# A change to a kernel

A Trainium2 kernel in raw Bass for eight cores. Each change is traced through the code before it is run; then its result is given, and at the end why.

## The inputs

From the reference program:

~~~python
kernel_name = 'mk_seq_postln_d1_jaxref_1024_6e1247'
def setup_inputs(seed: int = 0):
    np.random.seed(seed)
    _w = jnp.asarray
    def _L0_attn_setup():
        import jax, jax.numpy as jnp
        import numpy as np
        B, L, D = (4, 2048, 1024)
        S = 4096
        DV = 1024
        key = jax.random.key(seed)
        k1, k2, k3 = jax.random.split(key, 3)
        return {'inputs': jax.random.normal(k1, (B, L, D), dtype=jnp.float32), 'key_param_tokens': jax.random.normal(k2, (S, D), dtype=jnp.float32), 'value_param_tokens': jax.random.normal(k3, (S, DV), dtype=jnp.float32)}
    _L0_attn_in = _L0_attn_setup()
    def _L0_ffn_setup():
        import jax, jax.numpy as jnp
        import numpy as np
        B, S, D_MODEL, D_HIDDEN = (4, 2048, 1024, 4096)
        def act_quant(x):
            scale = 127.0 / jnp.clip(jnp.max(jnp.abs(x), axis=-1, keepdims=True), 1e-05)
            return jnp.clip(jnp.round(x * scale), -128, 127) / scale
        def weight_quant(w):
            scale = 1.0 / jnp.clip(jnp.mean(jnp.abs(w)), 1e-05)
            return jnp.clip(jnp.round(w * scale), -1, 1) / scale
        def bit_linear(x, w):
            xq = x + jax.lax.stop_gradient(act_quant(x) - x)
            wq = w + jax.lax.stop_gradient(weight_quant(w) - w)
            return jnp.einsum('bsd,hd->bsh', xq, wq)
        def depthwise_conv1d(x_bcl, w, b):
            y = jax.lax.conv_general_dilated(x_bcl, w, window_strides=(1,), padding=[(1, 1)], dimension_numbers=('NCH', 'OIH', 'NCH'), feature_group_count=x_bcl.shape[1])
            return y + b[None, :, None]
        key = jax.random.key(seed)
        ks = jax.random.split(key, 5)
        lim1 = 1.0 / np.sqrt(D_MODEL)
        lim2 = 1.0 / np.sqrt(D_HIDDEN)
        limc = 1.0 / np.sqrt(3.0)
        return {'x': jax.random.normal(ks[0], (B, S, D_MODEL), dtype=jnp.float32), 'w1': jax.random.uniform(ks[1], (D_HIDDEN, D_MODEL), jnp.float32, -lim1, lim1), 'conv_w': jax.random.uniform(ks[2], (D_HIDDEN, 1, 3), jnp.float32, -limc, limc), 'conv_b': jax.random.uniform(ks[3], (D_HIDDEN,), jnp.float32, -limc, limc), 'w2': jax.random.uniform(ks[4], (D_MODEL, D_HIDDEN), jnp.float32, -lim2, lim2)}
    _L0_ffn_in = _L0_ffn_setup()
    _d = {
        "L0_attn_inputs": _L0_attn_in["inputs"],
        "L0_attn_key_param_tokens": _L0_attn_in["key_param_tokens"],
        "L0_attn_value_param_tokens": _L0_attn_in["value_param_tokens"],
        "L0_ffn_w1": _L0_ffn_in["w1"],
        "L0_ffn_conv_w": _L0_ffn_in["conv_w"],
        "L0_ffn_conv_b": _L0_ffn_in["conv_b"],
        "L0_ffn_w2": _L0_ffn_in["w2"],
    }
    _x0 = _d["L0_attn_inputs"]
    _d["L0_attn_inputs"] = jax.random.normal(jax.random.fold_in(jax.random.key(seed), 1), (16, 2048, 1024), dtype=_x0.dtype)
    del _x0
    return _d
~~~

## The kernel

This version passes the check below. Parts that the changes do not touch are left out, as marked.

~~~python
import contextlib
import numpy as np
import concourse.bass as bass
import concourse.mybir as mybir
from concourse.ap import AP
from concourse.bass_utils import run_bass_kernel_spmd
F32 = mybir.dt.float32
BF16 = mybir.dt.bfloat16
I32 = mybir.dt.int32
I16 = mybir.dt.int16
I8 = mybir.dt.int8
F8 = mybir.dt.float8e4
# ... lines 13 to 17 left out
def W(*items):
    out = []
    for it in items:
        if it is None:
            continue
        if isinstance(it, tuple) and it and all(
                sub is None or isinstance(sub, tuple) for sub in it):
            for sub in it:
                if sub is not None and sub[1] > 0:
                    out.append(sub)
            continue
        s, v = it
        if v > 0:
            out.append((s, v))
    return tuple(out)
TRUNCATE_AT = None
class Sched:
# ... lines 35 to 43 left out
    def cur(self, sem):
        return (sem, self.cnt.get(sem, 0))
# ... lines 46 to 56 left out
    def barrier(self):
        f = W(*[(s, v) for s, v in self.cnt.items()])
        for e in ENGINES:
            self.streams[e].append((f, None, None, self.seq))
        self.seq += 1
# ... lines 62 to 85 left out
def build_core(D=1024, S=4096, H=4096, L=2048, Bc=2):
    TA = 512
    T = Bc * L
    d8, s32, h32 = D // 128, S // 128, H // 128
    nA = T // TA
    nT = TA // 128
    nW = T // TA
    nWq = L // TA
    sqrtS = float(np.float32(np.sqrt(S)))
    ndh = max(1, D // 512)
    dw = D // ndh
    nbn = max(1, D // 512)
    UW = 512
    NWT = 4
    nKc, nVc = 16, 16
    kc_w = S // nKc
# ... lines 102 to 106 left out
    xT_in = nc.dram_tensor("xT", [nA, 128, d8 * TA], F32, kind="ExternalInput").ap()
    kT_in = nc.dram_tensor("kT", [nKc, 128, d8 * kc_w], F32, kind="ExternalInput").ap()
    v_in = nc.dram_tensor("v", [128, s32 * D], F32, kind="ExternalInput").ap()
    w1T_in = nc.dram_tensor("w1T", [D, H], F32, kind="ExternalInput").ap()
    w2T_in = nc.dram_tensor("w2T", [H, D], F32, kind="ExternalInput").ap()
    cwb_in = nc.dram_tensor("cwb", [H, 4], F32, kind="ExternalInput").ap()
    out_hbm = nc.dram_tensor("out", [T, D], F32, kind="ExternalOutput").ap()
    y_sc = nc.dram_tensor("y_sc", [T, D], F32, kind="Internal").ap()
    yqT_sc = nc.dram_tensor("yqT_sc", [D, T], BF16, kind="Internal").ap()
    w1T_sc = nc.dram_tensor("w1T_sc", [D, H], F8, kind="Internal").ap()
# ... lines 117 to 123 stand in the diff
                 + [f"qs{i}" for i in range(2)] + [f"ql{i}" for i in range(2)]
                 + [f"qo{i}" for i in range(2)])
    sems = {s: outer.enter_context(nc.semaphore(s)) for s in sem_names}
    sc = Sched()
    O = sc.op
    pA = outer.enter_context(nc.psum_tensor("pA", [128, 2048], F32))
    pB = outer.enter_context(nc.psum_tensor("pB", [128, 1536], F32))
    pC = pB[:, 1024:1536]
    pDf = outer.enter_context(nc.psum_tensor("pD", [128, 512], F32))
    pD = pDf.bitcast(BF16)
    identb = sbuf("identb", [128, 128], BF16)
    identf = sbuf("identf", [128, 128], F32)
    ones_c = sbuf("ones_c", [128, 1], F32)
    ones_sq = sbuf("ones_sq", [128, 128], F32)
    ry_all = sbuf("ry_all", [128, T // 128], F32)
    R1 = sbuf("R1", [128, 16384], F32)
    R2 = sbuf("R2", [128, 16384], F32)
    R3 = sbuf("R3", [128, 8192], F32)
    mhalf = sbuf("mhalf", [128, 4], F32)
    cwb_sb = sbuf("cwb_sb", [128, h32 * 4], F32)
    wtot = sbuf("wtot", [128, 2], F32)
    wsc = sbuf("wsc", [128, 2], F32)
    mwv = sbuf("mwv", [128, 2], F32)
    m2s_col = sbuf("m2s_col", [128, 1], F32)
    def ident_init(g, buf):
# ... lines 149 to 182 stand in the diff
            W(last["xT"]), "qxT", 16)
    last = {k: None for k in ("xT", "mm1", "pC", "pD", "acc", "rl2", "y", "yqT", "ry", "mm2")}
    pA_free = [None] * 4
    pB_free = [None] * 2
    sq_free = [None] * 2
# ... lines 188 to 193 stand in the diff
        k_ok.append(O("gpsimd", lambda g, c=c: g.dma_start(
            out=KT[:, d8 * kc_w * c:d8 * kc_w * (c + 1)], in_=kT_in[c]),
            (), f"qk{c}", 16))
    O("gpsimd", lambda g: g.memset(identb[:], 0.0), (), "gp")
    O("gpsimd", lambda g: ident_init(g, identb), W(sc.cur("gp")), "gp")
    O("gpsimd", lambda g: g.memset(identf[:], 0.0), (), "gp")
    O("gpsimd", lambda g: ident_init(g, identf), W(sc.cur("gp")), "gp")
    for buf, val in ((ones_c, 1.0), (ones_sq, 1.0), (mhalf, -0.5)):
        O("gpsimd", lambda g, b=buf, v=val: g.memset(b[:], v), (), "gp")
    consts_ok = sc.cur("gp")
# ... lines 204 to 211 left out
    cwb_ok = sc.cur("qc")
# ... lines 213 to 221 left out
    wst = {"ld": 0, "n": 0, "free": [None] * NWT, "qfree": [None] * 2, "scale_ok": None}
    w_ld = {}
    def issue_wload():
# ... lines 225 to 228 left out
        src, _, r, cc, _ = units[u % nU]
# ... lines 230 to 265 left out
    def tern_unit(u):
        b, qb = u % NWT, u % 2
        _, dst, r, cc, col = units[u - nU]
# ... lines 269 to 279 left out
    means = list(range(nU))
    terns = list(range(nU, 2 * nU))
    def wstep(n, on_act=False):
        for _ in range(n):
            if means:
                mean_unit(means.pop(0), on_act)
                if not means:
                    mean_finalize()
            elif terns:
                tern_unit(terns.pop(0))
    def emit_yq(n, q_ok):
        b = n % 2
        for j in range(d8):
            O("tensor", lambda t, j=j, b=b: t.transpose(
                pD[:, 128 * j:128 * (j + 1)],
                yqb[b][:, 128 * j:128 * (j + 1)], identb[:]),
                W(q_ok, last["pD"], consts_ok) if j == 0 else (),
                "pe" if j == d8 - 1 else None)
        yqb_free[b] = sc.cur("pe")
        O("vector", lambda v, b=b: v.tensor_copy(yqT_sb[:], pD[:]),
          W(sc.cur("pe"), yqTs_free[0]), "ve")
        last["pD"] = sc.cur("ve")
        yqTs_free[0] = O("gpsimd", lambda s, n=n, b=b: s.dma_start(
# ... lines 303 to 309 stand in the diff
    for _ in range(NWT):
        issue_wload()
    def kcol(ss, j):
        return d8 * kc_w * (128 * ss // kc_w) + kc_w * j + (128 * ss) % kc_w
    pend_yq = []
    later = []
    def ln1(n, tt, zb, ps, banks, mm_ok, rl2_ok):
        t = {}
        def evac():
# ... lines 319 to 329 left out
        def aggr():
# ... lines 331 to 333 left out
            t["mv"] = sc.cur("ve")
            t["rstd"] = O("gpsimd", lambda g: g.tensor_tensor(
                rstd[:], ve1[:], mhalf[:, 0:1], ALU.pow),
                W(sc.cur("ve"), consts_ok), "gp")
        def norm():
            O("vector", lambda v: v.tensor_scalar(
                z[zb][:], z[zb][:], mv[:, 0:1], rstd[:], ALU.subtract, ALU.mult),
                W(t["rstd"], t["z"], t["mv"]), "ve")
            t["y"] = sc.cur("ve")
# ... lines 343 to 348 stand in the diff
        def scales():
            O("vector", lambda v: v.tensor_scalar(am[:, 0:1], am[:, 0:1], 1e-5, None, ALU.max),
              W(sc.cur("ve")), "ve")
            am_ok = sc.cur("ve")
            O("vector", lambda v: v.reciprocal(am[:, 1:2], am[:, 0:1]), W(am_ok), "ve")
            O("vector", lambda v: v.tensor_scalar(
                ry_all[:, n:n + 1], am[:, 0:1], 1.0 / 127.0, None, ALU.mult),
                W(am_ok), "ve")
            O("vector", lambda v: v.tensor_scalar(am[:, 1:2], am[:, 1:2], 127.0, None, ALU.mult),
# ... lines 358 to 374 left out
    def row_norms():
        for c in range(nT):
            O("tensor", lambda t, c=c: t.matmul(
                pC[:, c:c + 1], acc[:, 128 * c:128 * (c + 1)], ones_c[:],
                start=True, stop=True),
                W(acc_ok, last["pC"], consts_ok) if c == 0 else (),
                "pe" if c == nT - 1 else None)
        last["acc"] = sc.cur("pe")
        O("vector", lambda v: v.tensor_scalar(
            rl2a[:], pC[:, 0:nT], 1.0 / S, None, ALU.mult),
            W(sc.cur("pe"), last["rl2"]), "ve")
        last["pC"] = sc.cur("ve")
        last["rl2"] = O("gpsimd", lambda g: g.tensor_tensor(
# ... lines 388 to 644 stand in the diff
        hb, cb2 = c % 3, c % 3
        O("scalar", lambda s: s.activation(
            ca[cb2][:], htr[hb][:, 0:TA], AF.Identity,
            scale=cwb_sb[:, 4 * c:4 * c + 1], bias=cwb_sb[:, 4 * c + 3:4 * c + 4]),
            W(D1_tok[c], cwb_ok, ca_free[cb2]), "ac")
        a1 = sc.cur("ac")
        if all_vector(c):
            return a1, a1
        O("scalar", lambda s: s.activation(
# ... lines 654 to 662 left out
    def add_taps(c, a1, a2):
        hb, cb2 = c % 3, c % 3
# ... lines 665 to 676 left out
        htr_free[hb] = (d2, a2)
# ... lines 678 to 684 left out
    silu_tok = {}
    def silu(w, c0, nc_):
        edge = hc[:].rearrange("p (c t e) -> p c t e", e=2, t=TA)[
            :, c0 // 2:(c0 + nc_) // 2, 0:TA:TA - 1, :]
        eng, sem = ("vector", "ve") if all_vector(c0 + nc_ - 1) else ("gpsimd", "gp")
        e_ok = O(eng, lambda g: g.tensor_tensor(
            edge, corr_w[:, w, c0 // 2:(c0 + nc_) // 2, :, :], edge, ALU.add),
            W(add_tok[c0 + nc_ - 2], add_tok[c0 + nc_ - 1], hl_ok[c0 + nc_ - 1]), sem)
        silu_tok[c0 + nc_] = O("scalar", lambda s: s.activation(
            hc[:, TA * c0:TA * (c0 + nc_)], hc[:, TA * c0:TA * (c0 + nc_)], AF.Silu),
            W(e_ok), "ac")
    def part_max(c0, nc_, t0, t1, dst):
# ... lines 697 to 703 stand in the diff
    def finals_b(w, red_ok):
# ... lines 705 to 716 stand in the diff
        O("vector", lambda v: v.reciprocal(s24[:], am4[:]), W(am_ok), "ve")
# ... lines 718 to 730 stand in the diff
        hw = TA // 2
        o = hw * half
        src = hcp[:, NG // 2 * g:NG // 2 * (g + 1), :, o:o + hw]
        dst = hq[:].rearrange("p (c t) -> p c t", c=h32)[:, NG * g:NG * (g + 1), o:o + hw]
        O("vector", lambda v, k=k, src=src, o=o: v.tensor_tensor(
            qi[k][:].rearrange("p (c e t) -> p c e t", c=NG // 2, e=2), src,
            pDf[:, o:o + hw].unsqueeze(1).unsqueeze(1).to_broadcast([128, NG // 2, 2, hw]),
            ALU.mult),
            W(s2_ok[w], qi_free[k]), "ve")
        d5 = sc.cur("ve")
# ... lines 741 to 747 stand in the diff
        hq_ok[(w, half, g)] = qi_free[k]
    due = []
    def mm4(w, tt, k):
        pr = tt % 2
        half = tt // 2
        for h in range(ndh):
            O("tensor", lambda t, k=k, h=h, tt=tt, pr=pr: t.matmul(
                pA[:, 1024 * pr + 512 * h:1024 * pr + 512 * (h + 1)],
# ... lines 756 to 763 stand in the diff
                fr[f"hq{half}"] = sc.cur("pe")
            due.extend(ln2(w, tt, sc.cur("pe")))
    def ln2(w, tt, mm_ok):
        n = nT * w + tt
        pr, yb = tt % 2, n % 2
        t = {}
        def evac():
# ... lines 771 to 777 stand in the diff
                O("vector", lambda v, bb=bb: v.bn_stats(
                    bst[:, 6 * bb:6 * (bb + 1)], yw[yb][:, 512 * bb:512 * (bb + 1)]),
                    W(ev), "ve")
        def aggr():
            O("vector", lambda v: v.bn_aggr(mvb[:], bst[:]), W(sc.cur("ve")), "ve")
            t["mv"] = sc.cur("ve")
            O("vector", lambda v: v.tensor_scalar(veb[:], mvb[:, 1:2], 1e-5, None, ALU.add),
              W(t["mv"]), "ve")
            t["rs"] = O("gpsimd", lambda g: g.tensor_tensor(
                rsb[:], veb[:], mhalf[:, 0:1], ALU.pow), W(sc.cur("ve"), fr["rsb"]), "gp")
        def norm():
# ... lines 789 to 796 left out
                out=out_hbm[128 * n:128 * (n + 1), :], in_=yw[yb][:]), W(o_ok), f"qo{yb}", 16)
            if n + 2 < nW * nT:
                load_y(n + 2)
        return [evac, stats, aggr, norm]
    def step_due(n=1):
        for _ in range(n):
            if due:
                due.pop(0)()
    def take(mm, n):
# ... lines 806 to 811 stand in the diff
        if w + 1 == nW:
            take(mm, 8)
            for g in halves:
                quant(w, 1, g)
                take(mm, 8)
                step_due()
            while mm:
                take(mm, 8)
                step_due()
# ... lines 821 to 831 stand in the diff
            m3(w1, c)
            if len(prev) == 2:
                add_taps(*prev.pop(0))
# ... lines 835 to 853 stand in the diff
        add_taps(*prev.pop(0))
        silu(w1, 30, 2)
        if w1 + 1 < nW:
            load_window(w1 + 1)
        step_due()
        part_max(24, 4, 0, TA, pm)
        join_max()
        take(mm, 20)
# ... lines 862 to 868 left out
        d_ok = finals_b(w1, max_ok)
# ... lines 870 to 892 left out
def kernel(L0_attn_inputs, L0_attn_key_param_tokens, L0_attn_value_param_tokens,
# ... lines 894 to 897 left out
    w1 = np.asarray(L0_ffn_w1, dtype=np.float32)
    w2 = np.asarray(L0_ffn_w2, dtype=np.float32)
    S, D = k.shape
# ... lines 901 to 908 left out
    B, L, D = x.shape
# ... lines 910 to 925 left out
~~~

## The check

Each version is built for the chip and then run in the instruction-level simulator with its race detector on. The run must end, and the outputs must be finite and agree with the reference within bounds. A version can fail by a data race, a semaphore race, a deadlock, NaN or inf, wrong values, a read of memory that it has not written, or a refusal by the build. The simulator fills memory that was never written with NaN and refuses most reads of bytes that still belong to an earlier tile.

## Change 1, to the kernel above

~~~diff
--- before.py
+++ after.py
@@ -117,7 +117,7 @@
     w2T_sc = nc.dram_tensor("w2T_sc", [H, D], F8, kind="Internal").ap()
     outer = contextlib.ExitStack()
     sbuf = lambda name, shape, dt=F32: outer.enter_context(nc.sbuf_tensor(name, shape, dt))
-    sem_names = (["pe", "ve", "ac", "gp", "qc", "qxT", "qw1", "qw2", "qt", "qh"]
+    sem_names = (["pe", "ve", "ac", "gp", "qc", "qxT", "qw1", "qw1b", "qw2", "qt", "qh"]
                  + [f"qk{i}" for i in range(nKc)] + [f"qv{i}" for i in range(nVc)]
                  + [f"qx{i}" for i in range(3)] + [f"qy{i}" for i in range(3)]
                  + [f"qq{i}" for i in range(2)] + [f"qg{i}" for i in range(NWT)]
@@ -149,34 +149,61 @@
         return g.affine_select(out=buf[:], in_=buf[:], compare_op=ALU.not_equal,
                                fill=1.0, base=0, pattern=[[-1, 128]],
                                channel_multiplier=1)
-    pa = contextlib.ExitStack()
-    asb = lambda name, shape, dt=F32: pa.enter_context(nc.sbuf_tensor(name, shape, dt))
     KT = R1.bitcast(BF16)
     W8 = R1.bitcast(F8)
     W1T = W8[:, 0:d8 * H]
     W2T = W8[:, d8 * H:d8 * H + h32 * D]
     V_sb = R2.bitcast(BF16)
     g_sb = R3.bitcast(BF16)
-    xT_sb = asb("xT_sb", [128, d8 * TA], BF16)
-    z = [asb(f"z{i}", [128, D], F32) for i in range(3)]
-    qtmp = asb("qtmp", [128, D // 2], F32)
-    yqb = [asb(f"yqb{i}", [128, D], BF16) for i in range(2)]
-    yqT_sb = asb("yqT_sb", [128, D], BF16)
-    sq = [asb(f"sq{i}", [128, TA], F32) for i in range(2)]
-    acc = asb("acc", [128, TA], F32)
-    wtmp = [asb(f"wtmp{i}", [128, UW], F32) for i in range(NWT)]
-    wqi = asb("wqi", [128, UW], I16)
-    wqb = [asb(f"wqb{i}", [128, UW], F8) for i in range(2)]
     nU1 = (d8 * H) // UW
     nU2 = (h32 * D) // UW
-    wsum = asb("wsum", [128, nU1 + nU2], F32)
-    rl2 = asb("rl2", [128, nT], F32)
-    rl2a = asb("rl2a", [128, nT], F32)
-    bnst = asb("bnst", [128, nbn * 6], F32)
-    mv = asb("mv", [128, 2], F32)
-    ve1 = asb("ve1", [128, 1], F32)
-    rstd = asb("rstd", [128, 1], F32)
-    am = asb("am", [128, 2], F32)
+    nH = 2 * (nW - 1)
+    xT_sb = sbuf("xT_sb", [128, d8 * TA], BF16)
+    X = sbuf("X", [128, 4224], F32)
+    Z = sbuf("Z", [128, 5120], F32)
+    Xh, X8 = X.bitcast(I16), X.bitcast(F8)
+    Zb, Z8 = Z.bitcast(BF16), Z.bitcast(I8)
+    sq = [X[:, TA * i:TA * (i + 1)] for i in range(2)]
+    acc = X[:, 1024:1536]
+    wtmp = [X[:, 1536 + UW * i:1536 + UW * (i + 1)] for i in range(NWT)]
+    wqi = Xh[:, 2 * 3584:2 * 3584 + UW]
+    wqb = [X8[:, 4 * 3840 + UW * i:4 * 3840 + UW * (i + 1)] for i in range(2)]
+    wsum = X[:, 4096:4096 + nU1 + nU2]
+    z = [Z[:, D * i:D * (i + 1)] for i in range(3)]
+    qtmp = Z[:, 3072:3584]
+    yqb = [Zb[:, 2 * 3584 + D * i:2 * 3584 + D * (i + 1)] for i in range(2)]
+    yqT_sb = Zb[:, 2 * 4608:2 * 4608 + D]
+    yqTw = xT_sb
+    htr = [X[:, (TA + 2) * i:(TA + 2) * (i + 1)] for i in range(3)]
+    ca = [X[:, 1544 + TA * i:1544 + TA * (i + 1)] for i in range(3)]
+    corr = X[:, 3080:3080 + nW * h32 * 2]
+    S_sb = [X[:, 3592:3592 + TA], Z[:, 4608:5120]]
+    bord = X[:, 4104:4104 + 8 * nH]
+    yw = [Z[:, D * i:D * (i + 1)] for i in range(2)]
+    qi = [Z8[:, 4 * 2048 + 2048 * i:4 * 2048 + 2048 * (i + 1)] for i in range(2)]
+    runmax = Z[:, 3072:3584]
+    pm = Z[:, 3584:4096]
+    ct = Z[:, 4096:4608]
+    diag = pm
+    yqh = sbuf("yqh", [128, d8 * nH], BF16)
+    Sh = sbuf("Sh", [128, nH], F32)
+    shd = sbuf("shd", [128, nH], F32)
+    ryw = sbuf("ryw", [128, T // 128], F32)
+    am4 = sbuf("am4", [128, nT], F32)
+    s24 = sbuf("s24", [128, nT], F32)
+    rh2 = [sbuf(f"rh2{i}", [128, nT], F32) for i in range(2)]
+    bst = sbuf("bst", [128, 12], F32)
+    mvb = sbuf("mvb", [128, 2], F32)
+    veb = sbuf("veb", [128, 1], F32)
+    rsb = sbuf("rsb", [128, 1], F32)
+    nmr = sbuf("nmr", [128, 1], F32)
+    rl2 = sbuf("rl2", [128, nT], F32)
+    rl2a = sbuf("rl2a", [128, nT], F32)
+    bnst = sbuf("bnst", [128, nbn * 6], F32)
+    mv = sbuf("mv", [128, 2], F32)
+    ve1 = sbuf("ve1", [128, 1], F32)
+    rstd = sbuf("rstd", [128, 1], F32)
+    am = sbuf("am", [128, 2], F32)
     def load_xT(i):
         return O("gpsimd", lambda g, i=i: g.dma_start(
             out=xT_sb[:], in_=xT_in[i]),
@@ -188,6 +215,7 @@
     z_free = [None] * 3
     yqb_free = [None] * 2
     yqTs_free = [None]
+    y_st, yqT_st = {}, {}
     xT_ok = load_xT(0)
     k_ok, v_ok = [], []
     for c in range(nKc):
@@ -303,7 +331,7 @@
             out=yqT_sc.rearrange("(j p) t -> p j t", p=128)[:, :, 128 * n:128 * (n + 1)],
             in_=yqT_sb[:].rearrange("p (j t) -> p j t", j=d8)),
             W(sc.cur("ve")), "qq0", 16)
-        last["yqT"] = None
+        yqT_st[n] = yqTs_free[0]
     for n in range(3):
         load_x(n)
     wst["free"] = [v_ok[-1]] * NWT
@@ -343,6 +371,7 @@
             t["st"] = O("gpsimd", lambda s: s.dma_start(
                 out=y_sc[128 * n:128 * (n + 1), :], in_=z[zb][:]),
                 W(t["y"]), f"qy{zb}", 16)
+            y_st[n] = t["st"]
         def maxabs():
             O("vector", lambda v: v.reduce_max(
                 am[:, 0:1], z[zb][:], axis=AX.X, apply_absolute_value=True), W(t["y"]), "ve")
@@ -388,257 +417,162 @@
             rl2[:], rl2a[:], mhalf[:, 0:nT], ALU.pow),
             W(sc.cur("ve"), consts_ok), "gp")
         return last["rl2"]
-    def mm2(dst, tt, h, k, free):
+    def mm2(dst, tt, h, k, free, sig=False):
         O("tensor", lambda t: t.matmul(
             dst, g_sb[:, k * TA + 128 * tt:k * TA + 128 * (tt + 1)],
             V_sb[:, k * D + dw * h:k * D + dw * (h + 1)],
             start=(k == 0), stop=(k == s32 - 1)),
             W(g_ok[k], v_ok[k // vc_n], free if k == 0 else None),
-            "pe" if k == s32 - 1 else None)
-    for i in range(nA):
-        g_ok = []
-        for ss in range(s32):
-            b = ss % 2
-            lo = 512 * b
-            for j in range(d8):
-                O("tensor", lambda t, ss=ss, j=j, lo=lo: t.matmul(
-                    pB[:, lo:lo + TA],
-                    KT[:, kcol(ss, j):kcol(ss, j) + 128],
-                    xT_sb[:, j * TA:(j + 1) * TA],
-                    start=(j == 0), stop=(j == d8 - 1)),
-                    W(xT_ok, k_ok[(128 * ss) // kc_w], pB_free[b]) if j == 0 else (),
-                    "pe" if j == d8 - 1 else None)
-            mm_ok = sc.cur("pe")
-            O("scalar", lambda s, ss=ss, lo=lo: s.activation(
-                g_sb[:, ss * TA:(ss + 1) * TA], pB[:, lo:lo + TA], AF.Gelu),
-                W(mm_ok, last["mm2"] if ss == 0 and i > 0 else None), "ac")
-            pB_free[b] = sc.cur("ac")
-            g_ok.append(sc.cur("ac"))
-            O("scalar", lambda s, ss=ss, b=b: s.activation(
-                sq[b][:], g_sb[:, ss * TA:(ss + 1) * TA], AF.Square),
-                W(sc.cur("ac"), sq_free[b]), "ac")
-            if ss == 0:
-                O("vector", lambda v, b=b: v.tensor_copy(acc[:], sq[b][:]),
-                  W(sc.cur("ac"), last["acc"]), "ve")
-            else:
-                O("vector", lambda v, b=b: v.tensor_tensor(acc[:], acc[:], sq[b][:], ALU.add),
-                  W(sc.cur("ac"), acc_ok), "ve")
-            acc_ok = sc.cur("ve")
-            sq_free[b] = acc_ok
-            if later:
-                later.pop(0)()
-            elif i > 0 and (means or ss % 2 or i == nA - 1):
-                wstep(1)
-            if ss % 8 == 5 and pend_yq:
-                emit_yq(*pend_yq.pop(0))
-        while later:
-            later.pop(0)()
-        last["xT"] = sc.cur("pe")
-        if i + 1 < nA:
-            xT_ok = load_xT(i + 1)
-        if i == 0:
-            places = [(pA[:, 0:512], pA[:, 512:1024]), (pA[:, 1024:1536], pA[:, 1536:2048]),
-                      (pB[:, 0:512], pB[:, 512:1024])]
-            pB_old = (pB_free[0], pB_free[1])
-            m_ok = {}
-            for k in range(s32):
-                for tt in range(3):
-                    for h in range(ndh):
-                        mm2(places[tt][h], tt, h, k, pB_old if tt == 2 else None)
-                    m_ok[tt] = sc.cur("pe")
-                if k == 3:
-                    rl2_ok = row_norms()
-            parts = [ln1(tt, tt, tt, ps, banks, m_ok[tt], rl2_ok) for tt, ps, banks in (
-                (0, pA[:, 0:D], ((pA_free, 0), (pA_free, 1))),
-                (1, pA[:, 1024:1024 + D], ((pA_free, 2), (pA_free, 3))),
-                (2, pB[:, 0:D], ((pB_free, 0), (pB_free, 1))))]
-            for p in parts:
-                p[0]()
-            for step in parts[0][1:]:
-                step()
-            later += parts[1][1:] + parts[2][1:]
-        for tt in range(3 if i == 0 else 0, nT):
-            n = i * nT + tt
-            zb = n % 3
-            b0 = 0 if i == 0 else 2 * (tt % 2)
-            for h in range(ndh):
-                for k in range(s32):
-                    mm2(pA[:, 512 * (b0 + h):512 * (b0 + h) + dw], tt, h, k, pA_free[b0 + h])
-                mm_ok = sc.cur("pe")
-                if h == 0 and len(pend_yq) == 2:
-                    emit_yq(*pend_yq.pop(0))
-                if tt == 0 and h == 0:
-                    rl2_ok = row_norms()
-            steps = ln1(n, tt, zb, pA[:, 512 * b0:512 * b0 + D],
-                        ((pA_free, b0), (pA_free, b0 + 1)), mm_ok, rl2_ok)
-            if tt == nT - 1 and i + 1 < nA:
-                wstep(8, True)
-                later += steps
-                continue
-            for q, step in enumerate(steps):
-                step()
-                if i > 0 and q in (2, 7):
-                    wstep(3 if means else 1 + (q == 2), True)
-        last["mm2"] = sc.cur("pe")
-    wstep(len(terns))
-    while pend_yq:
-        emit_yq(*pend_yq.pop(0))
-    lastmm1 = last["xT"]
-    w1_free = W(lastmm1, wst["qfree"][0], wst["qfree"][1])
-    w1_ok = O("sync", lambda s: s.dma_start(
-        out=W1T[:, 0:d8 * H].rearrange("p (j h) -> p j h", j=d8),
-        in_=w1T_sc.rearrange("(j p) h -> p j h", p=128)), w1_free, "qw1", 16)
-    w2_ok = O("sync", lambda s: s.dma_start(
-        out=W2T[:].rearrange("p (c d) -> p c d", c=h32),
-        in_=w2T_sc.rearrange("(c p) d -> p c d", p=128)), w1_free, "qw2", 16)
-    pa.close()
-    sc.barrier()
+            "pe" if k == s32 - 1 or (sig and k % 2 == 1) else None)
     hc = R2
     hcp = hc[:].rearrange("p (c t e) -> p c e t", c=h32 // 2, e=2)
     hct = hc[:].rearrange("p (c t e) -> p t c e", c=h32 // 2, e=2)
     hq = R3.bitcast(BF16)
-    nH = 2 * (nW - 1)
-    yqTw = sbuf("yqTw", [128, d8 * TA], BF16)
-    yqh = sbuf("yqh", [128, d8 * nH], BF16)
-    corr = sbuf("corr", [128, nW * h32 * 2], F32)
-    Sh = sbuf("Sh", [128, nH], F32)
-    shd = sbuf("shd", [128, nH], F32)
-    ryw = sbuf("ryw", [128, T // 128], F32)
-    S_sb = [sbuf(f"S_sb{i}", [128, TA], F32) for i in range(2)]
-    htr = [sbuf(f"htr{i}", [128, TA + 2], F32) for i in range(3)]
-    ca = [sbuf(f"ca{i}", [128, TA], F32) for i in range(3)]
-    ct = sbuf("ct", [128, TA], F32)
-    runmax = sbuf("runmax", [128, TA], F32)
-    pm = sbuf("pm", [128, TA], F32)
-    diag = pm
-    qi = [sbuf(f"qi{i}", [128, 2048], I8) for i in range(2)]
-    yw = [sbuf(f"yw{i}", [128, D], F32) for i in range(2)]
-    am4 = sbuf("am4", [128, nT], F32)
-    s24 = sbuf("s24", [128, nT], F32)
-    rh2 = [sbuf(f"rh2{i}", [128, nT], F32) for i in range(2)]
-    bst = sbuf("bst", [128, 12], F32)
-    mvb = sbuf("mvb", [128, 2], F32)
-    veb = sbuf("veb", [128, 1], F32)
-    rsb = sbuf("rsb", [128, 1], F32)
-    nmr = sbuf("nmr", [128, 1], F32)
-    fr = {"yqTw": None, "S0": None, "S1": None, "pD": None, "diag": None, "red": None,
+    fr = {"yqTw": None, "S0": None, "S1": None, "diag": None, "red": None,
           "hq0": None, "hq1": None, "nmr": None, "rsb": None, "ct": None}
     ms_free = [None, None, None]
     htr_free = [None] * 3
     ca_free = [None] * 3
     hc_free = [None] * h32
     qi_free = [None] * 2
-    pA_free = [None, None]
     yw_free = [None, None]
     yl = {}
     S_ok, yq_ok, s2_ok, rh2_ok = {}, {}, {}, {}
     hq_ok = {}
     D1_tok, add_tok = {}, {}
+    got = {}
     def load_window(w):
         yq_ok[w] = O("sync", lambda s, w=w: s.dma_start(
             out=yqTw[:].rearrange("p (j t) -> p j t", j=d8),
             in_=yqT_sc.rearrange("(j p) t -> p j t", p=128)[:, :, TA * w:TA * (w + 1)]),
-            W(fr["yqTw"]), "qt", 16)
+            W(fr["yqTw"], yqT_st[nT * w + nT - 1]), "qt", 16)
     def load_y(n):
         yl[n] = O("sync", lambda s, n=n: s.dma_start(
             out=yw[n % 2][:], in_=y_sc[128 * n:128 * (n + 1), :]),
-            W(yw_free[n % 2]), f"ql{n % 2}", 16)
-    def diag_of(src, ready):
+            W(yw_free[n % 2], y_st[n]), f"ql{n % 2}", 16)
+    def load_ffn():
+        fr["yqTw"] = last["xT"]
+        load_window(0)
+        w1v = W1T[:, 0:d8 * H].rearrange("p (j h) -> p j h", j=d8)
+        w1s = w1T_sc.rearrange("(j p) h -> p j h", p=128)
+        w_free = W(last["xT"], wst["qfree"][0], wst["qfree"][1])
+        got["w1"] = [O("sync", lambda s, q=q: s.dma_start(
+            out=w1v[:, :, H // 2 * q:H // 2 * (q + 1)],
+            in_=w1s[:, :, H // 2 * q:H // 2 * (q + 1)]), w_free, ("qw1", "qw1b")[q], 16)
+            for q in range(2)]
+        got["w2"] = O("sync", lambda s: s.dma_start(
+            out=W2T[:].rearrange("p (c d) -> p c d", c=h32),
+            in_=w2T_sc.rearrange("(c p) d -> p c d", p=128)), w_free, "qw2", 16)
+    def diag_of(src, ready, buf):
         O("vector", lambda v: v.tensor_tensor(
-            diag[:].rearrange("p (c t) -> p c t", c=nT),
+            buf[:].rearrange("p (c t) -> p c t", c=nT),
             identf[:].unsqueeze(1).to_broadcast([128, nT, 128]),
             src.unsqueeze(2).to_broadcast([128, nT, 128]), ALU.mult),
-            W(ready, fr["diag"]), "ve")
+            W(ready, fr["diag"], consts_ok, yqb_free[0]), "ve")
         return sc.cur("ve")
-    def rows_to_all(dst_psum, free_tok, ready):
-        fr["diag"] = O("tensor", lambda t: t.matmul(dst_psum, ones_sq[:], diag[:],
+    def rows_to_all(dst_psum, free_tok, ready, buf):
+        fr["diag"] = O("tensor", lambda t: t.matmul(dst_psum, ones_sq[:], buf[:],
                                                     start=True, stop=True),
                        W(ready, free_tok), "pe")
         return fr["diag"]
-    def s_prep_a(w):
-        return diag_of(ryw[:, nT * w:nT * (w + 1)], ryw_ok)
-    def s_prep_b(w, ready):
-        ok = rows_to_all(pDf[:], fr["pD"], ready)
+    def s_prep_a(w, buf):
+        return diag_of(ryw[:, nT * w:nT * (w + 1)], got["ryw"], buf)
+    def s_prep_b(w, ready, buf):
+        ok = rows_to_all(pDf[:], last["pD"], ready, buf)
         S_ok[w] = O("scalar", lambda s: s.activation(S_sb[w % 2][:], pDf[:], AF.Copy),
-                    W(ok, fr[f"S{w % 2}"]), "ac")
-        fr["pD"] = S_ok[w]
-    load_window(0)
-    for n in range(2):
-        load_y(n)
-    for b in range(1, nW):
-        O("sync", lambda s, b=b: s.dma_start(
-            out=yqh[:].rearrange("p (j e) -> p j e", j=d8)[:, :, 2 * b - 2:2 * b],
-            in_=yqT_sc.rearrange("(j p) t -> p j t", p=128)[:, :, TA * b - 1:TA * b + 1]),
-            (), "qh", 16)
-    yqh_ok = sc.cur("qh")
-    O("vector", lambda v: v.tensor_scalar(ryw[:], ry_all[:], mwv[:, 0:1], None, ALU.mult),
-      W(wst["mw_ok"]), "ve")
-    ryw_ok = sc.cur("ve")
-    O("vector", lambda v: v.memset(corr[:], 0.0), (), "ve")
-    for i in range(3):
-        O("vector", lambda v, i=i: v.memset(htr[i][:], 0.0), (), "ve")
-    zero_ok = sc.cur("ve")
-    O("vector", lambda v: v.tensor_scalar(
-        shd[:, 0:nH:2], ryw[:, nT - 1:T // 128 - 1:nT], identf[:, 127:128], None, ALU.mult),
-        W(ryw_ok), "ve")
-    O("vector", lambda v: v.tensor_scalar(
-        shd[:, 1:nH:2], ryw[:, nT:T // 128:nT], identf[:, 0:1], None, ALU.mult),
-        W(ryw_ok), "ve")
-    for b in range(nWq, nW, nWq):
-        O("vector", lambda v, b=b: v.memset(shd[:, 2 * b - 2:2 * b], 0.0),
-          W(sc.cur("ve")), "ve")
-    O("tensor", lambda t: t.matmul(pDf[:, 0:nH], ones_sq[:], shd[:], start=True, stop=True),
-      W(sc.cur("ve")), "pe")
-    O("vector", lambda v: v.tensor_copy(Sh[:], pDf[:, 0:nH]), W(sc.cur("pe")), "ve")
-    sh_ok = sc.cur("ve")
-    fr["pD"] = sh_ok
-    s_prep_b(0, s_prep_a(0))
+                    W(ok, fr[f"S{w % 2}"], yqTs_free[0] if w == 1 else None), "ac")
+        last["pD"] = S_ok[w]
+    def ffn_setup():
+        old = W(last["acc"], wst["qfree"][0], wst["qfree"][1])
+        O("vector", lambda v: v.memset(corr[:], 0.0), old, "ve")
+        for i in range(3):
+            O("vector", lambda v, i=i: v.memset(htr[i][:, 0:TA + 2:TA + 1], 0.0), old, "ve")
+        got["zero"] = sc.cur("ve")
+        scale_rows(0, nT)
+        s_prep_b(0, s_prep_a(0, ca[2]), ca[2])
+    def scale_rows(n0, n1):
+        O("vector", lambda v: v.tensor_scalar(
+            ryw[:, n0:n1], ry_all[:, n0:n1], mwv[:, 0:1], None, ALU.mult),
+            W(wst["mw_ok"], sc.cur("ve")), "ve")
+        got["ryw"] = sc.cur("ve")
+    def borders_setup():
+        for b in range(1, nW):
+            O("sync", lambda s, b=b: s.dma_start(
+                out=yqh[:].rearrange("p (j e) -> p j e", j=d8)[:, :, 2 * b - 2:2 * b],
+                in_=yqT_sc.rearrange("(j p) t -> p j t", p=128)[:, :, TA * b - 1:TA * b + 1]),
+                W(yqT_st[nT * b]), "qh", 16)
+        got["yqh"] = sc.cur("qh")
+        scale_rows(nT, T // 128 - nT + 1)
+        O("vector", lambda v: v.tensor_scalar(
+            shd[:, 0:nH:2], ryw[:, nT - 1:T // 128 - 1:nT], identf[:, 127:128], None,
+            ALU.mult), W(got["ryw"]), "ve")
+        O("vector", lambda v: v.tensor_scalar(
+            shd[:, 1:nH:2], ryw[:, nT:T // 128:nT], identf[:, 0:1], None, ALU.mult),
+            W(got["ryw"]), "ve")
+        for b in range(nWq, nW, nWq):
+            O("vector", lambda v, b=b: v.memset(shd[:, 2 * b - 2:2 * b], 0.0),
+              W(sc.cur("ve")), "ve")
+        O("tensor", lambda t: t.matmul(pDf[:, 0:nH], ones_sq[:], shd[:],
+                                       start=True, stop=True),
+          W(sc.cur("ve"), last["pD"]), "pe")
+        O("vector", lambda v: v.tensor_copy(Sh[:], pDf[:, 0:nH]), W(sc.cur("pe")), "ve")
+        last["pD"] = got["sh"] = sc.cur("ve")
+    def border_mm(o):
+        for c in range(8 * o, 8 * o + 8):
+            for j in range(d8):
+                O("tensor", lambda t, c=c, j=j: t.matmul(
+                    pB[:, 1024 + nH * c:1024 + nH * (c + 1)],
+                    W1T[:, j * H + 128 * c:j * H + 128 * (c + 1)],
+                    yqh[:, j * nH:(j + 1) * nH], start=(j == 0), stop=(j == d8 - 1)),
+                    W(got["yqh"], got["w1"][c // 16], ms_free[2]) if j == 0 else (),
+                    "pe" if j == d8 - 1 else None)
+        got[("hp", o)] = sc.cur("pe")
+    def border_corr(o):
+        hp = pB[:, 1024 + 8 * nH * o:1024 + 8 * nH * (o + 1)].rearrange(
+            "p (c n) -> p c n", c=8)
+        bv = bord[:].rearrange("p (c n) -> p c n", c=8)
+        O("vector", lambda v: v.tensor_tensor(
+            bv, hp, Sh[:].unsqueeze(1).to_broadcast([128, 8, nH]), ALU.mult),
+            W(got[("hp", o)], got["sh"], sc.cur("ve")), "ve")
+        ok = ms_free[2] = sc.cur("ve")
+        cv = corr.rearrange("p (w c e q) -> p e c q w", w=nW, e=2, q=2)
+        tv = cwb_sb[:].rearrange("p (c q k) -> p k c q", q=2, k=4)
+        sv = bord[:].rearrange("p (c q w e) -> p e c q w", q=2, e=2, w=nW - 1)
+        for e, tap, w0 in ((0, 0, 1), (1, 2, 0)):
+            for q in range(2):
+                O("vector", lambda v, e=e, tap=tap, w0=w0, q=q: v.tensor_tensor(
+                    cv[:, e, 4 * o:4 * o + 4, q, w0:w0 + nW - 1], sv[:, e, :, q, :],
+                    tv[:, tap, 4 * o:4 * o + 4, q].unsqueeze(2).to_broadcast(
+                        [128, 4, nW - 1]), ALU.mult),
+                    W(ok, got["zero"], cwb_ok), "ve")
+        for c in range(8 * o, 8 * o + 8):
+            hl_ok[c] = sc.cur("ve")
     hl_ok = [None] * h32
+    win = [0]
     corr_w = corr[:].rearrange("p (w c e q) -> p w c e q", w=nW, e=2, q=2)
     def m3(w, c):
-        b = c % 2
-        lo = 512 * (c % 3)
+        bk = c % (3 if w else 2)
+        lo = 512 * bk
         for j in range(d8):
             O("tensor", lambda t, c=c, j=j, lo=lo: t.matmul(
                 pB[:, lo:lo + TA],
                 W1T[:, j * H + 128 * c:j * H + 128 * (c + 1)],
                 yqTw[:, j * TA:(j + 1) * TA], start=(j == 0), stop=(j == d8 - 1)),
-                W(yq_ok[w], w1_ok, ms_free[c % 3]) if j == 0 else (),
+                W(yq_ok[w], got["w1"][c // 16], ms_free[bk]) if j == 0 else (),
                 "pe" if j == d8 - 1 else None)
         ok = sc.cur("pe")
-        if w == 0:
-            for j in range(d8):
-                O("tensor", lambda t, c=c, j=j: t.matmul(
-                    pA[:, 1024 + 512 * b:1024 + 512 * b + nH],
-                    W1T[:, j * H + 128 * c:j * H + 128 * (c + 1)],
-                    yqh[:, j * nH:(j + 1) * nH], start=(j == 0), stop=(j == d8 - 1)),
-                    W(yqh_ok, hl_ok[c - 2] if c >= 2 else None) if j == 0 else (),
-                    "pe" if j == d8 - 1 else None)
-        hok = sc.cur("pe")
         if c == h32 - 1:
             fr["yqTw"] = ok
         hb = c % 3
         O("vector", lambda v, lo=lo, hb=hb: v.tensor_tensor(
             htr[hb][:, 1:TA + 1], pB[:, lo:lo + TA], S_sb[w % 2][:], ALU.mult),
-            W(ok, S_ok[w], htr_free[hb], zero_ok), "ve")
-        ms_free[c % 3] = sc.cur("ve")
+            W(ok, S_ok[w], htr_free[hb], got["zero"]), "ve")
+        ms_free[bk] = sc.cur("ve")
         D1_tok[c] = sc.cur("ve")
         if c == h32 - 1:
             fr[f"S{w % 2}"] = sc.cur("ve")
-        if w == 0:
-            o = 1024 + 512 * b
-            for e, tap, w0 in ((0, 0, 1), (1, 2, 0)):
-                hl_ok[c] = O("vector", lambda v, c=c, e=e, tap=tap, w0=w0, o=o:
-                             v.scalar_tensor_tensor(
-                                 corr_w[:, w0:w0 + nW - 1, c // 2, e, c % 2],
-                                 pA[:, o + e:o + nH:2],
-                                 cwb_sb[:, 4 * c + tap:4 * c + tap + 1], Sh[:, e:nH:2],
-                                 ALU.mult, ALU.mult),
-                             W(hok, sh_ok, zero_ok, cwb_ok), "ve")
-            if c == h32 - 1:
-                pA_free[1] = sc.cur("ve")
     def tap_mid(c):
-        return c % 3 == 1 and c < h32 - 2
+        return win[0] > 0 and c % 3 == 1 and c < h32 - 2
     def all_vector(c):
         return c == h32 - 1
     def taps(c):
@@ -697,7 +631,7 @@
         O("vector", lambda v: v.tensor_reduce(
             dst[:, t0:t1], hct[:, t0:t1, c0 // 2:(c0 + nc_) // 2, :], axis=AX.XY, op=ALU.max,
             apply_absolute_value=True),
-            W(silu_tok[c0 + nc_], fr["red"], fr["diag"], sc.cur("ve")), "ve")
+            W(silu_tok[c0 + nc_], yqb_free[0], fr["red"], fr["diag"], sc.cur("ve")), "ve")
     def join_max():
         O("vector", lambda v: v.tensor_tensor(runmax[:], pm[:], runmax[:], ALU.max),
           W(sc.cur("ve")), "ve")
@@ -705,12 +639,12 @@
         for c in range(nT):
             O("tensor", lambda t, c=c: t.transpose(
                 pDf[:, 128 * c:128 * (c + 1)], runmax[:, 128 * c:128 * (c + 1)], identf[:]),
-                W(red_ok, fr["pD"]) if c == 0 else (), "pe" if c == nT - 1 else None)
+                W(red_ok, last["pD"]) if c == 0 else (), "pe" if c == nT - 1 else None)
         fr["red"] = sc.cur("pe")
         O("vector", lambda v: v.reduce_max(
             am4[:], pDf[:].rearrange("p (c t) -> p c t", c=nT), axis=AX.X),
             W(sc.cur("pe")), "ve")
-        fr["pD"] = sc.cur("ve")
+        last["pD"] = sc.cur("ve")
         O("vector", lambda v: v.tensor_scalar(am4[:], am4[:], 1e-5, None, ALU.max),
           W(sc.cur("ve")), "ve")
         am_ok = sc.cur("ve")
@@ -718,13 +652,13 @@
         O("vector", lambda v: v.tensor_scalar(s24[:], s24[:], 127.0, None, ALU.mult),
           W(sc.cur("ve")), "ve")
         s24_ok = sc.cur("ve")
-        d_ok = diag_of(s24[:], s24_ok)
+        d_ok = diag_of(s24[:], s24_ok, diag)
         O("vector", lambda v, w=w: v.tensor_scalar(
             rh2[w % 2][:], am4[:], m2s_col[:], None, ALU.mult), W(am_ok), "ve")
         rh2_ok[w] = sc.cur("ve")
         return d_ok
     def finals_c(w, ready):
-        s2_ok[w] = rows_to_all(pDf[:], fr["pD"], ready)
+        s2_ok[w] = rows_to_all(pDf[:], last["pD"], ready, diag)
     NG = 8
     def quant(w, half, g):
         k = (half * (h32 // NG) + g) % 2
@@ -741,7 +675,7 @@
         if half == 1:
             for c in range(NG * g, NG * (g + 1)):
                 hc_free[c] = d5
-            fr["pD"] = d5
+            last["pD"] = d5
         qi_free[k] = O("scalar", lambda s, k=k, dst=dst: s.activation(
             dst, qi[k][:].rearrange("p (c t) -> p c t", c=NG), AF.Copy),
             W(d5, fr[f"hq{half}"]), "ac")
@@ -756,8 +690,8 @@
                 hq[:, TA * k + 128 * tt:TA * k + 128 * (tt + 1)],
                 W2T[:, D * k + dw * h:D * k + dw * (h + 1)],
                 start=(k == 0), stop=(k == h32 - 1)),
-                W(hq_ok[(w, half, k // NG)], w2_ok,
-                  pA_free[pr] if k == 0 else None) if h == 0 else (),
+                W(hq_ok[(w, half, k // NG)], got["w2"],
+                  pA_free[2 * pr] if k == 0 else None) if h == 0 else (),
                 "pe" if k == h32 - 1 and h == ndh - 1 else None)
         if k == h32 - 1:
             if tt % 2 == 1:
@@ -771,7 +705,7 @@
             O("vector", lambda v: v.scalar_tensor_tensor(
                 yw[yb][:], pA[:, 1024 * pr:1024 * pr + D], rh2[w % 2][:, tt:tt + 1], yw[yb][:],
                 ALU.mult, ALU.add), W(mm_ok, rh2_ok[w], yl.pop(n)), "ve")
-            pA_free[pr] = sc.cur("ve")
+            pA_free[2 * pr] = sc.cur("ve")
         def stats():
             ev = sc.cur("ve")
             for bb in range(2):
@@ -806,6 +740,119 @@
         for _ in range(n):
             if mm:
                 mm4(*mm.pop(0))
+    for i in range(nA):
+        g_ok = []
+        for ss in range(s32):
+            b = ss % 2
+            lo = 512 * b
+            for j in range(d8):
+                O("tensor", lambda t, ss=ss, j=j, lo=lo: t.matmul(
+                    pB[:, lo:lo + TA],
+                    KT[:, kcol(ss, j):kcol(ss, j) + 128],
+                    xT_sb[:, j * TA:(j + 1) * TA],
+                    start=(j == 0), stop=(j == d8 - 1)),
+                    W(xT_ok, k_ok[(128 * ss) // kc_w], pB_free[b]) if j == 0 else (),
+                    "pe" if j == d8 - 1 else None)
+            mm_ok = sc.cur("pe")
+            O("scalar", lambda s, ss=ss, lo=lo: s.activation(
+                g_sb[:, ss * TA:(ss + 1) * TA], pB[:, lo:lo + TA], AF.Gelu),
+                W(mm_ok, last["mm2"] if ss == 0 and i > 0 else None), "ac")
+            pB_free[b] = sc.cur("ac")
+            g_ok.append(sc.cur("ac"))
+            O("scalar", lambda s, ss=ss, b=b: s.activation(
+                sq[b][:], g_sb[:, ss * TA:(ss + 1) * TA], AF.Square),
+                W(sc.cur("ac"), sq_free[b]), "ac")
+            if ss == 0:
+                O("vector", lambda v, b=b: v.tensor_copy(acc[:], sq[b][:]),
+                  W(sc.cur("ac"), last["acc"]), "ve")
+            else:
+                O("vector", lambda v, b=b: v.tensor_tensor(acc[:], acc[:], sq[b][:], ALU.add),
+                  W(sc.cur("ac"), acc_ok), "ve")
+            acc_ok = sc.cur("ve")
+            sq_free[b] = acc_ok
+            if later:
+                later.pop(0)()
+            elif i > 0 and (means or ss % 2 or ss % 8 == 0 or i == nA - 1):
+                wstep(1)
+            if ss % 8 == 5 and pend_yq:
+                emit_yq(*pend_yq.pop(0))
+        while later:
+            later.pop(0)()
+        last["xT"] = sc.cur("pe")
+        if i + 1 < nA:
+            xT_ok = load_xT(i + 1)
+        if i == 0:
+            places = [(pA[:, 0:512], pA[:, 512:1024]), (pA[:, 1024:1536], pA[:, 1536:2048]),
+                      (pB[:, 0:512], pB[:, 512:1024])]
+            pB_old = (pB_free[0], pB_free[1])
+            m_ok = {}
+            for k in range(s32):
+                for tt in range(3):
+                    for h in range(ndh):
+                        mm2(places[tt][h], tt, h, k, pB_old if tt == 2 else None)
+                    m_ok[tt] = sc.cur("pe")
+                if k == 3:
+                    rl2_ok = row_norms()
+            parts = [ln1(tt, tt, tt, ps, banks, m_ok[tt], rl2_ok) for tt, ps, banks in (
+                (0, pA[:, 0:D], ((pA_free, 0), (pA_free, 1))),
+                (1, pA[:, 1024:1024 + D], ((pA_free, 2), (pA_free, 3))),
+                (2, pB[:, 0:D], ((pB_free, 0), (pB_free, 1))))]
+            for p in parts:
+                p[0]()
+            for step in parts[0][1:]:
+                step()
+            later += parts[1][1:] + parts[2][1:]
+        if i == nA - 1:
+            wstep(len(terns))
+            load_ffn()
+        for tt in range(3 if i == 0 else 0, nT if i + 1 < nA else 2):
+            n = i * nT + tt
+            zb = n % 3
+            b0 = 0 if i == 0 else 2 * (tt % 2)
+            for h in range(ndh):
+                for k in range(s32):
+                    mm2(pA[:, 512 * (b0 + h):512 * (b0 + h) + dw], tt, h, k, pA_free[b0 + h])
+                mm_ok = sc.cur("pe")
+                if h == 0 and len(pend_yq) == 2:
+                    emit_yq(*pend_yq.pop(0))
+                if tt == 0 and h == 0:
+                    rl2_ok = row_norms()
+                    if i == nA - 1:
+                        ffn_setup()
+            steps = ln1(n, tt, zb, pA[:, 512 * b0:512 * b0 + D],
+                        ((pA_free, b0), (pA_free, b0 + 1)), mm_ok, rl2_ok)
+            if tt == nT - 1 and i + 1 < nA:
+                wstep(8, True)
+                later += steps
+                continue
+            for q, step in enumerate(steps):
+                step()
+                if i > 0 and q in (2, 7):
+                    wstep(3 if means else 1 + (q == 2), True)
+            if i == nA - 1:
+                while pend_yq:
+                    emit_yq(*pend_yq.pop(0))
+        last["mm2"] = sc.cur("pe")
+    tiles = {}
+    def values(k):
+        for tt in (2, 3):
+            for h in range(ndh):
+                b0 = 2 * (tt % 2)
+                mm2(pA[:, 512 * (b0 + h):512 * (b0 + h) + dw], tt, h, k, pA_free[b0 + h],
+                    tt == 3 and h == 1)
+            tiles[tt] = sc.cur("pe")
+        if k == s32 - 1:
+            hc_free[k - 1] = hc_free[k] = fr["hq0"] = fr["hq1"] = sc.cur("pe")
+            for tt in (2, 3):
+                b0 = 2 * (tt % 2)
+                n = (nA - 1) * nT + tt
+                due.extend(ln1(n, tt, n % 3, pA[:, 512 * b0:512 * b0 + D],
+                               ((pA_free, b0), (pA_free, b0 + 1)), tiles[tt], rl2_ok))
+                due.append(lambda: emit_yq(*pend_yq.pop(0)))
+        elif k % 2 == 1:
+            hc_free[k - 1] = hc_free[k] = sc.cur("pe")
+    ms_free[0], ms_free[1], ms_free[2] = pB_free[0], pB_free[1], last["pC"]
+    borders_setup()
     for w in range(-1, nW):
         mm = [(w, tt, k) for tt in range(nT) for k in range(h32)] if w >= 0 else []
         halves = [0, 1, 2, 3] if w >= 0 else []
@@ -821,11 +868,16 @@
             step_due(len(due))
             break
         w1 = w + 1
+        win[0] = w1
+        first = w1 == 0
         prev = []
         if halves:
             quant(w, 1, halves.pop(0))
         for c in range(h32):
-            if c < 4:
+            if first and c < 16:
+                values(2 * c)
+                values(2 * c + 1)
+            elif c < 4:
                 take(mm, 8)
             elif c >= 6 and c % 8 != 7:
                 take(mm, 1)
@@ -835,19 +887,33 @@
             prev.append((c,) + taps(c))
             if c >= 6 and c % 4 == 2:
                 silu(w1, c - 6, 4)
-            if c in (12, 20, 27):
-                part_max(c // 8 * 8 - 8, 8, 0, TA // 2, runmax if c == 12 else pm)
-            if c in (13, 21, 28):
-                part_max(c // 8 * 8 - 8, 8, TA // 2, TA, runmax if c == 13 else pm)
-                if c > 13:
-                    join_max()
+            if first and c in (2, 5, 8, 11):
+                border_mm((c - 2) // 3)
+            if first and c in (3, 6, 9, 12):
+                border_corr((c - 3) // 3)
+            for q, at in enumerate((25, 27, 29) if first else (12, 20, 27)):
+                if c == at:
+                    part_max(8 * q, 8, 0, TA // 2, pm if q else runmax)
+                if c == at + 1:
+                    part_max(8 * q, 8, TA // 2, TA, pm if q else runmax)
+                    if q:
+                        join_max()
+            if first and c == 25:
+                scale_rows(T // 128 - nT + 1, T // 128)
+                yw_free[0], yw_free[1] = z_free[0], z_free[1]
+                qi_free[0] = qi_free[1] = z_free[2]
+                fr["ct"] = yqb_free[1]
+                for n in range(2):
+                    load_y(n)
             if c % 2 == 1 and halves:
                 quant(w, 1, halves.pop(0))
-            if c == 7 and w1 + 1 < nW:
-                s_ready = s_prep_a(w1 + 1)
-            if c == 10 and w1 + 1 < nW:
-                s_prep_b(w1 + 1, s_ready)
-            if 2 <= c < 28:
+            if c == (25 if first else 7) and w1 + 1 < nW:
+                s_ready = s_prep_a(w1 + 1, diag)
+            if c == (26 if first else 10) and w1 + 1 < nW:
+                s_prep_b(w1 + 1, s_ready, diag)
+            if first and c >= 16:
+                step_due(2)
+            elif 2 <= c < 28:
                 step_due()
         silu(w1, 28, 2)
         add_taps(*prev.pop(0))
~~~

### Trace

1. The hunks, in order.
- Semaphores: `qw1b` is added.
- Allocation: the `pa` stack goes. `X` and `Z` hold aliased buffers for both phases, and `yqTw` becomes `xT_sb`. Small tiles live throughout.
- New tokens: `y_st` and `yqT_st`.
- `mm2` gains `sig`. The attention loop moves below the helpers, and `pa.close()` and `sc.barrier()` go.
- `load_ffn`, `ffn_setup`, `scale_rows` and `borders_setup` replace the straight-line setup, and `border_mm` and `border_corr` the `w == 0` parts of `m3`.
- `m3` uses two banks in window 0. `tap_mid` depends on `win`. `fr["pD"]` becomes `last["pD"]`, and `pA_free` has four entries.
- Tiles 30 and 31 move into `values`, inside window 0, and the part maxima move to 25 to 30.

2. Space. `X` is 16896 bytes, `Z` 20480 and `xT_sb` 8192, together 45568. R1, R2 and R3 take 163840. Constants take about 1968 and the small tiles about 700. The sum is near 212076, and rounding each small tile to 32 bytes gives about 212576. The Trainium skill's SBUF page gives about 208 KiB usable, 212992. It fits, and the old phase A had the same 45568 bytes of large buffers, so omitted allocations are not newly squeezed by them.

3. Alias map in f32 columns.
- X: `sq` 0-1024, `acc` to 1536, `wtmp` to 3584, `wqi` to 3840, `wqb` to 4096, `wsum` to 4224. Over it lie `htr` 0-1542, `ca` 1544-3080, `corr` 3080-3592, `S_sb[0]` 3592-4104 and `bord` 4104-4216.
- Z: `yw` covers z0 and z1, and `qi` covers 2048-3072, which is z2. `runmax` is `qtmp`, `pm` is `yqb[0]`, `ct` is `yqb[1]` and `S_sb[1]` is `yqT_sb`.
- No two buffers of the FFN phase overlap, apart from the intended `diag = pm`.

4. Can X be overwritten while still in use? `ffn_setup` runs at i=7, tt=0, after `row_norms`. `old = W(last["acc"], wst["qfree"][0], wst["qfree"][1])` waits for the PE read of `acc`, which itself waited for the adds that read `sq`. `wstep(len(terns))` came earlier, so no later weight unit touches X. The store tokens close the chain wtmp, wqi, wqb. `m3` waits `got["zero"]`, and ACT writes `ca` after `D1_tok`. `ca[2]` serves as the first diagonal; its PE read precedes `S_ok[0]`, which D1 awaits. That ordering closes.

5. R1 and `xT_sb`. `last["xT"] = sc.cur("pe")` precedes `load_ffn`, so the last `KT` and `xT_sb` reads are covered. The scratch stores are covered by both `qfree` tokens, as in the old `w1_free`. The W1 halves have separate semaphores; chunk c reads columns 128c up to 128c+127, so `got["w1"][c // 16]` is the correct half.

6. DRAM scratch without the barrier. `load_window(w)` waits `yqT_st[4w+3]`. Each yqT store follows a copy that waited for the previous store, so the `qq0` value of tile n implies all earlier tiles. The border DMA for b reads tiles 4b-1 and 4b and waits `yqT_st[4b]`; the last is 28. Is 28 emitted yet? `while pend_yq:` drains after tt=0 and tt=1, so 28 and 29 are out. `load_y` waits `y_st[n]`.

7. Row scales. `scale_rows(0, 4)`, then (4, 29), then (29, 32). The border scalars read ryw[3,7..27] and ryw[4,8..28], seven each, all within 0 to 28. Tiles 29 to 31 are scaled at c=25 and used only by window 7. At that point `ry_all[31]` must exist (step 9).

8. V against hc. Pair c//2 of hc is 1024 f32 columns, which is exactly V blocks k=c and c+1 for even c. At c=0, `values(0)` and `values(1)` run and the signal on tt=3, h=1, k=1 sets `hc_free[0]` and `[1]`. At c=7, k=14 and 15 run, while blocks 6 and 7 were freed at c=3. At c=15, k=31 sets 30, 31, `hq0` and `hq1`. The Trainium skill's TensorE page says matmuls complete in program order, so that signal covers tt=2 and both h. The hc writer's line is left out; `hc_free` already guarded it against `quant` across windows.

9. Are the tile 30 and 31 steps all emitted before c=25? The printed `ln1` steps are evac, aggr, norm (with the store), maxabs and scales, and the caller tests `q in (2, 7)`, so at least eight exist. The return line is left out. With eight, due holds 2*(8+1)=18. One runs at c=15 and two at each of c=16 to 24, giving 19. All 18 are out before c=25, so `z_free`, `yqb_free`, `yqTs_free` and `ry_all` are final there. Nine steps would make 20, with only the last `emit_yq` late; nothing printed indicates nine.

10. Z takeover. `load_y(0)` and `load_y(1)` wait `z_free[0]` and `z_free[1]`, which belong to n=30 and 31. `qi_free` takes `z_free[2]` from n=29. The assignment of `z_free` is left out, but the old x loads waited on it before overwriting z. `part_max` at c=25 writes `qtmp` on VectorE after the yqT copy of tile 31, which waited for PE and hence for every reader of `qtmp` feeding yqb[1]; the op also waits `sc.cur("ve")`. `S_sb[1]` waits `yqTs_free[0]`. `ct` gets `yqb_free[1]`, and `win[0] > 0` keeps the mid-tap path out of window 0.

11. `pm` is also diag. At c=25 `s_prep_a` writes it and at c=26 PE reads it. `part_max` into `pm` at 27 waits `fr["diag"]`, and the join follows at 28. The third group runs at 29 and 30 and needs `silu_tok[24]`, set at c=26.

12. PSUM. `values` uses pA banks 0-3 and waits `pA_free` of each at k=0. `m3` in window 0 uses pB banks 0 and 1, and border results use bank 2, columns 1024 to 1472. `ms_free[2]` starts as `last["pC"]`, and `border_mm(1)` at c=5 waits the VectorE read at c=3. Border groups open and close one at a time, so clearing the written bits destroys no open sum. `mm4` waits only `pA_free[2*pr]` for two banks; each evacuation is one VectorE instruction that reads both banks, so the other bank is ordered too. Users of pD pass through `last["pD"]`.

13. Border arithmetic. `bord` holds 8*14=112 values, split (4,2,7,2). `cv` slices are [128,4,7], as are `sv` and the broadcast taps. e=0 takes tap 0 into windows 1-7 and e=1 takes tap 2 into windows 0-6, as in the removed code. `bord` reuse waits `sc.cur("ve")`. Chunks 0-7 get `hl_ok` at c=3, before `silu` at c=6; the last group, 24-31, gets it at c=12.

14. Deadlock. Each new token is taken from an operation emitted earlier, so no queue waits on a later emission. New lambdas bind loop indices by default arguments or function parameters, so late execution does not change them.

15. The riskiest access is the c=25 takeover of Z; the 19 step slots for 18 steps and the tokens copied there close it. The remaining doubt is in omitted lines (`z_free`, the step count, the ct path). No fault follows from the printed lines, so the forecast is a pass.

Verdict before the run: it passes the check (chance of passing: 82 in 100).

### Result

The version passed the check.

## Why change 1 passed

A near version failed with a data race:

~~~text
RaceCondition: Single-core race (core 0)
READ(Z) without proper synchronization with prior op WRITE(Z) that updates ql0 to 16, but this READ only waited on ql0 >= 0. The prior op is SDMA packets on HWDGE queue of SP (qSPDynamicHW) engines 0,1,2,3,4,5,6,7,8,9,10,11,12,13,14,15 (#396 on engine 0).
Prior Instruction I-711 :  SP DMACopy out=[dt.float32@Z_set:[[5120, 128], [1, 1024]]] in=[dt.float32@y_sc_set:[[1024, 128], [1, 1024]]] queue=qSPDynamicHW mode=Copy oob_is_err=True cce_op=AluOpType.bypass single_packet=False ant_dge_precooked=True  update:S[ql0]+=16
[cut]
~~~

From that version to this one:

~~~diff
--- before.py
+++ after.py
@@ -469,5 +469,5 @@
             identf[:].unsqueeze(1).to_broadcast([128, nT, 128]),
             src.unsqueeze(2).to_broadcast([128, nT, 128]), ALU.mult),
-            W(ready, fr["diag"], consts_ok), "ve")
+            W(ready, fr["diag"], consts_ok, yqb_free[0]), "ve")
         return sc.cur("ve")
     def rows_to_all(dst_psum, free_tok, ready, buf):
@@ -901,11 +901,14 @@
             if first and c == 25:
                 scale_rows(T // 128 - nT + 1, T // 128)
+                yw_free[0], yw_free[1] = z_free[0], z_free[1]
+                qi_free[0] = qi_free[1] = z_free[2]
+                fr["ct"] = yqb_free[1]
                 for n in range(2):
                     load_y(n)
             if c % 2 == 1 and halves:
                 quant(w, 1, halves.pop(0))
-            if c == (26 if first else 7) and w1 + 1 < nW:
+            if c == (25 if first else 7) and w1 + 1 < nW:
                 s_ready = s_prep_a(w1 + 1, diag)
-            if c == (27 if first else 10) and w1 + 1 < nW:
+            if c == (26 if first else 10) and w1 + 1 < nW:
                 s_prep_b(w1 + 1, s_ready, diag)
             if first and c >= 16:
~~~

The most fragile place is `yw[0]`, which is now `Z[:, D * i:D * (i + 1)]` at i=0, the same bytes as `z[0]`. Tile 30 (30 % 3 = 0) still works in `z[0]` during window 0, because `values` defers its LayerNorm through `due`. `load_y(0)`, emitted at c=25, writes those bytes on the SP queue. Its wait is `W(yw_free[n % 2], y_st[n])`, and `y_st[0]` belongs to a tile stored long before. Only `yw_free[0], yw_free[1] = z_free[0], z_free[1]` ties the load to the last users of z0 and z1.

The near version lacks that line, so `yw_free` is still None. Its message names I-711, a 1024-column copy from `y_sc` into `Z` that updates `ql0`, and a READ of `Z` that waited only on `ql0 >= 0`. The reader is cut from the message; it is likely an operation of tile 30 on `z[0]`. The same hunk gives `qi` and `ct` their tokens; a version lacking only those is not run.

The token is final in time if `ln1` returns eight steps, which the print does not show: 18 deferred steps then meet 1 slot at c=15 and 18 at c=16 to 24. The message shows the deciding rule: a write by the SP queue and a read by another engine of the same bytes need a semaphore order. The code shows why it was missing: `yw_free` starts as None and does not inherit the tokens of `z_free`.

The trace in hindsight. The forecast was right. Step 10 decided it, naming the `z_free` takeover before `load_y(0)` and `load_y(1)`; step 9 supplied the count, 1 + 18 = 19 slots against 2*(8+1) = 18 steps, given eight steps in `ln1`. The space total of 212076 bytes, the 45568 bytes of the old large buffers and the 112 border values recount correctly. Steps 9 and 10 rested on left-out lines: the return of `ln1` and the assignments of `z_free`. Step 8 rested on the unprinted writer of `hc`. The pass settles these doubts for the simulator only; nothing was run on a chip.

To carry over. When two phases come to share one buffer under different names and a barrier is dropped, check that each first write under the new name waits on the final free token of the old name, and that the deferred steps producing that token are emitted before it is copied.
